# A change to a kernel

A Trainium2 kernel in raw Bass. Each change is traced through the code before it is run; then its result is given, and at the end why.

## The inputs

The reference program's inputs, by name, type and shape:

~~~text
x: float32 [32, 128, 256]
ctx_1024: float32 [32, 128, 256]
fside_BxSxS2_0: float32 [32, 128, 128]
mask_BxS2_ff1: float32 [32, 128]
L0_attn_Wq: float32 [256, 256]
L0_attn_Wk: float32 [256, 256]
L0_attn_Wv: float32 [256, 256]
L0_attn_Wo: float32 [256, 256]
L0_xattn_Wq: float32 [256, 256]
L0_xattn_bq: float32 [256]
L0_xattn_Wk: float32 [256, 256]
L0_xattn_bk: float32 [256]
L0_xattn_Wv: float32 [256, 256]
L0_xattn_bv: float32 [256]
L0_xattn_Wo: float32 [256, 256]
L0_xattn_bo: float32 [256]
L0_ffn_w_gate: float32 [1024, 256]
L0_ffn_w_up: float32 [1024, 256]
L0_ffn_w_down: float32 [256, 1024]
~~~

## The kernel

This version passes the check below. Parts that the changes do not touch are left out, as marked.

~~~python
from contextlib import ExitStack
import numpy as np
import concourse.bass as bass
from concourse import mybir
F32 = mybir.dt.float32
F32R = mybir.dt.float32r
F16 = mybir.dt.float16
BF16 = mybir.dt.bfloat16
ALU = mybir.AluOpType
ACT = mybir.ActivationFunctionType
AXX = mybir.AxisListType.X
P = 128
B, T, D = 32, 128, 256
H, DH = 16, 16
KT = D // P
INNER = 1024
IT = INNER // P
HG = 4
NG = H // HG
VW = DH + 1
SLOTS = 4
PART_OF_SLOT = {"q": (0, 0, 1, 1), "k": (0, 1, 0, 1)}
EPS = 1e-5
SCALE = DH ** -0.5
NEG = -1e30
MAGIC = 1.5 * 2.0 ** 23
QMAX = 127.0
GB = 4
NGRP = B // GB
LOOP_FIRST, LOOP_LAST = 1, B // 4 - 1
class Unit:
    def __init__(self, i, u):
        self.i, self.u = i, u
    def n(self, k=0, times=1):
        return self.i * (4 * times) + (self.u + k) * times
    def half(self, k, times):
        return self.i * (2 * times) + (self.u + k) // 2 * times
    def par(self, k=0):
        return (self.u + k) % 2
    def pair_par(self, k=0):
        return (self.u + k) // 2 % 2
    def has(self, k):
        return not isinstance(self.i, int) or 0 <= 4 * self.i + self.u + k < B
# ... lines 44 to 59 left out
def heads(ap):
    return ap.rearrange("p (h d) -> p h d", d=DH)
def over_heads(ap):
    return ap.unsqueeze(1).to_broadcast([ap.shape[0], HG, ap.shape[1]])
def setup_block(nc, m, a):
    with ExitStack() as ctx:
        def sb(name, shape, dt):
            return ctx.enter_context(nc.sbuf_tensor(name, shape, dt))
        def sem(name):
            return ctx.enter_context(nc.semaphore(name))
# ... lines 70 to 94 left out
        def _(sp):
            for n in ("gate", "up", "down"):
                sp.dma_start(raw[n][:, :].rearrange("p (k n) -> p k n", n=a[n].shape[1]),
                             a[n].rearrange("(k p) n -> p k n", p=P)).then_inc(ffn_loaded, 16)
        @block.scalar
        def _(act):
            for dst, src in loads:
                act.dma_start(dst, src).then_inc(loaded, 16)
            act.wait_ge(loaded, 16 * len(loads))
            nc.scalar.copy(m.ident[:, :], consts[:, 0:P]).then_inc(act_step, 1)
            nc.scalar.copy(m.ident_bf[:, :], consts[:, 0:P]).then_inc(act_step, 1)
            nc.scalar.copy(m.causal[:, :, :], consts[:, P:3 * P].rearrange("p (s t) -> p s t", s=2)).then_inc(act_step, 1)
            nc.scalar.copy(m.head_rows[:, :, :], sel_raw[:, :].rearrange("p (h t) -> p h t", t=P)).then_inc(act_step, 1)
            for n in ("wo1", "wo2"):
                nc.scalar.copy(m.split[n][0][:, :, :], m.wt[n][:, :, :]).then_inc(act_step, 1)
            act.wait_ge(act_step, 6)
        @block.gpsimd
        def _(pool):
            nc.gpsimd.memset(ones[:, :], 1.0).then_inc(ones_set, 1)
            nc.gpsimd.memset(m.minus_half[:, :], -0.5).then_inc(ones_set, 1)
            nc.gpsimd.memset(m.eps_col[:, :], EPS).then_inc(ones_set, 1)
            pool.wait_ge(ones_set, 3)
            for j, n in enumerate(("wo1", "wo2")):
                pool.wait_ge(act_step, 5 + j)
                nc.gpsimd.tensor_tensor(m.split[n][1][:, :, :], m.wt[n][:, :, :], m.split[n][0][:, :, :].bitcast(F32),
                                        ALU.subtract).then_inc(ones_set, 1)
            pool.wait_ge(ones_set, 5)
        @block.tensor
        def _(pe):
            pe.wait_ge(ones_set, 1)
            pe.wait_ge(sizes_done, 3)
            nc.tensor.matmul(m.bank[0][:, 0:3], ones[:, :], sizes[:, :], start=True, stop=True).then_inc(sums_done, 1)
        @block.vector
        def _(dve):
            dve.wait_ge(ffn_loaded, 48)
            for j, n in enumerate(("gate", "up", "down")):
                nc.vector.tensor_reduce(sizes[:, j:j + 1], raw[n][:, :], AXX, ALU.add,
                                        apply_absolute_value=True).then_inc(sizes_done, 1)
            dve.wait_ge(sums_done, 1)
            link(dve, nc.vector.tensor_scalar(m.mean_size[:, :], m.bank[0][:, 0:3], 1.0 / (INNER * D), 1e-5,
                                              ALU.mult, ALU.max), step, 1)
            link(dve, nc.vector.reciprocal(inv[:, :], m.mean_size[:, :]), step, 2)
            for j, n in enumerate(("gate", "up", "down")):
                r = raw[n][:, :]
                link(dve, nc.vector.tensor_scalar(r, r, inv[:, j:j + 1], MAGIC, ALU.mult, ALU.add), step, 3 + 3 * j)
                link(dve, nc.vector.tensor_scalar(r, r, MAGIC, 1.0, ALU.subtract, ALU.min), step, 4 + 3 * j)
                link(dve, nc.vector.tensor_scalar(m.ternary[n][:, :, :].rearrange("p k n -> p (k n)"), r, -1.0, None,
                                                  ALU.max), step, 5 + 3 * j)
            link(dve, nc.vector.tensor_scalar(m.gate_col[:, :], m.mean_size[:, 0:1], 0.5 / QMAX, None, ALU.mult), step, 12)
            link(dve, nc.vector.scalar_tensor_tensor(out=m.prod_col[:, :], in0=m.gate_col[:, :], scalar=1.0 / QMAX,
                                                in1=m.mean_size[:, 1:2], op0=ALU.mult, op1=ALU.mult), step, 13)
            link(dve, nc.vector.tensor_scalar(m.down_col[:, :], m.mean_size[:, 2:3], 1.0 / QMAX, None, ALU.mult), step, 14)
            dve.wait_ge(loaded, 16 * len(loads))
            link(dve, nc.vector.tensor_scalar(m.key_neg[:, :], m.key_neg[:, :], 0.0, NEG, ALU.is_equal, ALU.mult), step, 15)
            link(dve, nc.vector.tensor_scalar(m.key_col[:, :], m.key_col[:, :], 0.0, NEG, ALU.is_equal, ALU.mult), step, 16)
            link(dve, nc.vector.tensor_scalar(m.nan_col[:, :], m.nan_col[:, :], 0.0, 3e38, ALU.is_equal, ALU.mult), step, 17)
            link(dve, nc.vector.tensor_scalar(m.nan_col[:, :], m.nan_col[:, :], 3e38, 0.0, ALU.mult, ALU.mult), step, 18)
            for j in range(2):
                for v in (m.v_self, m.v_cross):
                    nc.vector.memset(v[j][:, :, :, 1, DH], 0.0)
                    nc.vector.memset(v[j][:, :, :, 0, DH], 1.0)
            nc.vector.memset(inv[:, 0:1], 0.0).then_inc(step, 1)
            dve.wait_ge(step, 19)
def projection_block(nc, m, a):
    with ExitStack() as ctx:
        def sb(name, shape, dt):
            return ctx.enter_context(nc.sbuf_tensor(name, shape, dt))
        def sem(name):
            return ctx.enter_context(nc.semaphore(name))
        TOK = GB * T
# ... lines 165 to 178 left out
        t_ps, ht_ready = sem("t_ps"), sem("ht_ready")
# ... lines 180 to 185 left out
        STORES = 8 * 16
# ... lines 187 to 195 left out
        def _(sp):
            def load(i, v):
                j = i * 2 + v
                sp.dma_start(m.x[:, bass.ts(j, GB), :], a["x"][bass.ts(j, GB)].rearrange("b t d -> t b d")).then_inc(x_in[v], 16)
                sp.dma_start(ctx_t[v][:, :, :], a["ctx_t"][:, bass.ts(j, TOK)].rearrange("(k p) t -> p k t", p=P)).then_inc(c_in[v], 16)
            def store(i, v):
                j = i * 2 + v
                sp.wait_ge(q_lo, j * 2 + 2)
                sp.wait_ge(k2_lo, j * 2 + 2)
                sp.wait_ge(k_lo, j * 2 + 2)
                for n in ("q1", "k1", "k2"):
                    for s in range(2):
                        sp.dma_start(m.scratch[n][s, :, bass.ts(j, TOK)].rearrange("(k p) t -> p k t", p=P),
                                     part[n][v][:, s, :, :]).then_inc(stored[v], 16)
                sp.wait_ge(v_lo, j * 2 + 2)
                sp.wait_ge(v2_lo, j * 2 + 2)
                for n, t in (("v1", m.v_self), ("v2", m.v_cross)):
                    sp.dma_start(m.scratch[n][bass.ts(j, GB)].rearrange("b t f -> t b f"),
                                 t[v][:, :, :, :, :].rearrange("p b h s d -> p b (h s d)")).then_inc(stored[v], 16)
            load(0, 0)
            load(0, 1)
            def unit(i, v, _):
                if not isinstance(i, int) or i < NGRP // 2 - 1:
                    sp.wait_ge(k2_ps, i * 4 + 2 * v + 2)
                    load(i + 1, v)
                store(i, v)
            over_groups(sp, unit)
            for v in range(2):
                sp.wait_ge(stored[v], STORES * NGRP // 2)
        @block.tensor
        def _(pe):
            def turn(i, v):
                j = i * 2 + v
                pe.wait_ge(h_ready, j + 1)
                wait(pe, ht_ready, j * 2)
                for k in range(KT):
                    for b in range(GB):
                        last = nc.tensor.transpose(m.bank[6 + k][:, b * T:(b + 1) * T],
                                                   h[v][:, b, k * P:(k + 1) * P], m.ident[:, :])
                    last.then_inc(t_ps, 1)
            def width_major(w, rhs, banks, done):
                for mt in range(KT):
                    for k in range(KT):
                        last = nc.tensor.matmul(m.bank[banks + mt][:, :], m.wt[w][:, k, mt * P:(mt + 1) * P],
                                                rhs[:, k, :], start=(k == 0), stop=(k == KT - 1))
                    last.then_inc(done, 1)
            def token_major(w, lhs, banks, done):
                for b in range(GB):
# ... lines 244 to 247 left out
                    if b % 2:
                        last.then_inc(done, 1)
            def unit(i, v, more):
                j = i * 2 + v
                pe.wait_ge(ht_ready, j * 2 + 2)
                wait(pe, k_lo, j * 2)
                width_major("wq1", h_t[v], 0, q_ps)
                pe.wait_ge(c_in[v], i * 16 + 16)
                wait(pe, v2_full, j * 2)
                width_major("wk2", ctx_t[v], 2, k2_ps)
                pe.wait_ge(q_lo, j * 2 + 2)
                width_major("wk1", h_t[v], 0, k_ps)
                wait(pe, v_lo, j * 2)
                token_major("wv1", h_t[v], 4, v_ps)
                if more:
                    turn(i + (v + 1) // 2, (v + 1) % 2)
                pe.wait_ge(k2_full, j * 2 + 2)
                token_major("wv2", k_full, 2, v2_ps)
# ... lines 266 to 268 left out
        def _(act):
            def turned(i, v):
                j = i * 2 + v
                for k in range(KT):
                    act.wait_ge(t_ps, j * 2 + k + 1)
                    nc.scalar.copy(h_t[v][:, k, :], m.bank[6 + k][:, :]).then_inc(ht_ready, 1)
            def unit(i, v, more):
                j = i * 2 + v
                wait(act, stored[v], i * STORES)
                for mt in range(KT):
                    act.wait_ge(q_ps, j * 2 + mt + 1)
                    nc.scalar.mul(part["q1"][v][:, 0, mt, :], m.bank[mt][:, :], SCALE).then_inc(q_hi, 1)
                wait(act, k2_lo, j * 2)
                for mt in range(KT):
                    act.wait_ge(k2_ps, j * 2 + mt + 1)
                    nc.scalar.activation(k_full[:, mt, :], m.bank[2 + mt][:, :], ACT.Identity,
                                         bias=m.bias_k[:, mt:mt + 1]).then_inc(k2_full, 1)
                for mt in range(KT):
                    act.wait_ge(k_ps, j * 2 + mt + 1)
                    nc.scalar.copy(part["k1"][v][:, 0, mt, :], m.bank[mt][:, :]).then_inc(k_hi, 1)
                for c in range(2):
                    act.wait_ge(v_ps, j * 2 + c + 1)
                    nc.scalar.copy(m.v_self[v][:, 2 * c:2 * c + 2, :, 0, 0:DH],
                                   m.bank[4 + c][:, :].rearrange("p (b h d) -> p b h d", h=H, d=DH)).then_inc(v_hi, 1)
                if more:
                    turned(i + (v + 1) // 2, (v + 1) % 2)
                for c in range(2):
                    act.wait_ge(v2_full, j * 2 + c + 1)
                    nc.scalar.copy(m.v_cross[v][:, 2 * c:2 * c + 2, :, 0, 0:DH],
                                   v_full[:, 2 * c:2 * c + 2, :].rearrange("p b (h d) -> p b h d", d=DH)).then_inc(v2_hi, 1)
            turned(0, 0)
            over_groups(act, unit)
# ... lines 301 to 357 left out
        def _(pool):
            def rsqrt(i, v):
                j = i * 2 + v
                pool.wait_ge(ve_ready, j + 1)
                nc.gpsimd.tensor_tensor(rstd[:, :], ve[:, :], m.minus_half[:, :], ALU.pow).then_inc(rs_ready, 1)
            def unit(i, v, more):
                j = i * 2 + v
                for mt in range(KT):
                    pool.wait_ge(k2_hi, j * 2 + mt + 1)
                    nc.gpsimd.tensor_tensor(part["k2"][v][:, 1, mt, :], k_full[:, mt, :], part["k2"][v][:, 0, mt, :],
                                            ALU.subtract).then_inc(k2_lo, 1)
                if more:
                    rsqrt(i + (v + 1) // 2, (v + 1) % 2)
                for c in range(2):
                    pool.wait_ge(v2_hi, j * 2 + c + 1)
                    nc.gpsimd.tensor_tensor(m.v_cross[v][:, 2 * c:2 * c + 2, :, 1, 0:DH],
                                            v_full[:, 2 * c:2 * c + 2, :].rearrange("p b (h d) -> p b h d", d=DH),
                                            m.v_cross[v][:, 2 * c:2 * c + 2, :, 0, 0:DH], ALU.subtract).then_inc(v2_lo, 1)
            rsqrt(0, 0)
            over_groups(pool, unit)
def attention_block(nc, m, a, cross):
    tag = "x" if cross else "s"
    qn, kn, vn, wo = ("q2", "k2", "v2", "wo2") if cross else ("q1", "k1", "v1", "wo1")
    DRAIN = 5 if cross else 2
    LN = 7 if cross else 2
    with ExitStack() as ctx:
        def sb(name, shape, dt):
            return ctx.enter_context(nc.sbuf_tensor(f"{tag}_{name}", shape, dt))
        def sem(name):
            return ctx.enter_context(nc.semaphore(f"{tag}_{name}"))
        s_bank, st_bank = m.bank[0:2], m.bank[2:4]
        y_bank, g_bank, u_bank, w_bank = m.bank[4:8]
        w_bf = w_bank[:, :].bitcast(BF16)
        ht_bf = u_bank[:, :].bitcast(BF16)
        mt_bf = (s_bank[0] if cross else u_bank)[:, :].bitcast(BF16)
        qs = [sb(f"q_stack{j}", [SLOTS * DH, H, 2 * T], F16) for j in range(2)]
        ks = [sb(f"k_stack{j}", [SLOTS * DH, H, 2 * T], F16) for j in range(2)]
        v = [sb(f"v{j}", [P, H, 2, VW], F16) for j in range(2)]
        neg_max = sb("neg_max", [P, H], F32)
        nm = sb("nm", [P, 2, H], BF16)
        nm_t = sb("nm_t", [2 * H, T], BF16)
        p_hi = sb("p_hi", [P, H, T], F16)
        p_lo = sb("p_lo", [P, H, T], F16)
        p_full = [sb(f"p_full{j}", [P, HG, T], F32) for j in range(2)]
        l_safe = sb("l_safe", [P, H], F32)
        l_inv = sb("l_inv", [P, H], F32)
        y = sb("y", [P, D], F32)
        yt_full = sb("yt_full", [P, KT, T], F32)
        yt_hi = sb("yt_hi", [P, KT, T], F32R)
        yt_lo = sb("yt_lo", [P, KT, T], F32R)
        stats = sb("stats", [P, 6], F32)
        mv = sb("mv", [P, 2], F32)
        ve = sb("ve", [P, 1], F32)
# ... lines 411 to 414 left out
        s_ready, max_done, nm_step, nm_ready = sem("s_ready"), sem("max_done"), sem("nm_step"), sem("nm_ready")
        mt_ps, mt_ready, st_ready, exp_done, pl_done = (
            sem("mt_ps"), sem("mt_ready"), sem("st_ready"), sem("exp_done"), sem("pl_done"))
        pv_done, y_step, y_ready, yt_ps, yt_mid, yt_ready, wo_done = (
            sem("pv_done"), sem("y_step"), sem("y_ready"), sem("yt_ps"), sem("yt_mid"), sem("yt_ready"), sem("wo_done"))
        pool_step = sem("pool_step")
        x_step, ve_ready, rs_ready, h_ready, ht_ps, ht_ready = (
            sem("x_step"), sem("ve_ready"), sem("rs_ready"), sem("h_ready"), sem("ht_ps"), sem("ht_ready"))
        if cross:
            raw_n = [sb(f"raw_n{j}", [P, T], F32) for j in range(2)]
# ... lines 425 to 461 left out
        def _(sp):
# ... lines 463 to 473 left out
            def unit(t):
                if cross and t.has(3):
                    sp.wait_ge(posn_ready, t.n(2))
                    load_raw("side", raw_n, rawn_in, t.n(3), t.par(3))
                if cross and t.has(2):
                    sp.wait_ge(post_mid, t.n(1))
                    load_raw("side_t", raw_t, rawt_in, t.n(2), t.par(2))
                if t.u % 2 and t.has(3):
                    sp.wait_ge(st_ready, t.n(1, NG))
                    load_stacks(t.half(3, 1), t.pair_par(3))
                if t.has(1) and t.has(-1):
                    sp.wait_ge(pv_done, t.n(0))
                    load_v(t.n(1), t.par(1))
                if not cross and t.u % 2 == 0 and t.has(-4):
                    sp.wait_ge(q_lo, t.half(-2, 1))
                    for s in range(2):
                        sp.dma_start(m.scratch["q2"][s, :, bass.ts(t.half(-4, 1), 2 * T)].rearrange("(k p) t -> p k t", p=P),
                                     q_part[t.pair_par(-4)][:, s, :, :]).then_inc(q_stored[t.pair_par(-4)], 16)
                if cross and t.has(-5):
                    sp.wait_ge(out_ready, t.n(-4))
                    sp.dma_start(a["out"][t.n(-5)], m.x[:, t.n(-5), :]).then_inc(out_done, 16)
# ... lines 495 to 510 left out
            else:
                for j in range(2):
                    sp.wait_ge(q_stored[j], 32 * (B // 4 + 1))
        @block.tensor
        def _(pe):
            def scores(t, k, g):
                bank, par, half = s_bank[g % 2], t.pair_par(k), t.par(k) * T
                wait(pe, max_done, t.n(k, NG) + g - (0 if cross and g == 1 else 1))
                if g == 0:
                    pe.wait_ge(stack_in[par], pair_count(t, k))
                    if cross:
                        wait(pe, mt_ready, t.n(k))
                    if cross:
                        pe.wait_ge(posn_ready, t.n(k + 1))
                if cross:
                    nc.tensor.matmul(bank[:, :], ident_r[:, :], over_heads(pos_n[t.par(k)][:, :]),
                                     start=True, stop=False, skip_group_check=True)
                else:
                    nc.tensor.matmul(bank[:, :], m.ident_bf[:, :], over_heads(m.causal[:, 0, :]),
                                     start=True, stop=False, skip_group_check=True)
                for j in range(HG):
                    hd = g * HG + j
                    last = nc.tensor.matmul(bank[:, j * T:(j + 1) * T], qs[par][:, hd, half:half + T],
                                            ks[par][:, hd, half:half + T], start=False, stop=(j == HG - 1),
                                            skip_group_check=True)
                last.then_inc(s_ready, 1)
            def pair_count(t, k):
                slots = 2 * SLOTS * 16
# ... lines 539 to 541 left out
            def turned_scores(t, g):
                bank, par, half = st_bank[g % 2], t.pair_par(), t.par() * T
                wait(pe, exp_done, t.n(0, NG) + g - 1)
                if g == 0:
                    pe.wait_ge(mt_ready, t.n(1))
                    if cross:
                        pe.wait_ge(post_ready, t.n(1))
                if cross:
                    nc.tensor.matmul(bank[:, :], ident_r[:, :], over_heads(pos_hi[t.par()][:, :]),
                                     start=True, stop=False, skip_group_check=True)
                    nc.tensor.matmul(bank[:, :], ident_r[:, :], over_heads(pos_lo[t.par()][:, :]),
                                     start=False, stop=False, skip_group_check=True)
                else:
                    nc.tensor.matmul(bank[:, :], m.ident_bf[:, :], over_heads(m.causal[:, 1, :]),
                                     start=True, stop=False, skip_group_check=True)
                for j in range(HG):
                    hd = g * HG + j
                    nc.tensor.matmul(bank[:, j * T:(j + 1) * T], m.head_rows[:, hd, :], nm_t[:, :],
                                     start=False, stop=False, skip_group_check=True)
                    last = nc.tensor.matmul(bank[:, j * T:(j + 1) * T], ks[par][:, hd, half:half + T],
                                            qs[par][:, hd, half:half + T], start=False, stop=(j == HG - 1),
                                            skip_group_check=True)
                last.then_inc(st_ready, 1)
            def turn_max(t, k):
                pe.wait_ge(nm_ready, t.n(k + 1))
                nc.tensor.transpose(mt_bf[0:2 * H, 0:T], nm[:, :, :].rearrange("p s h -> p (s h)"),
                                    m.ident_bf[:, :]).then_inc(mt_ps, 1)
            def weighted_values(t, k, g):
                pe.wait_ge(pl_done, t.n(k, NG) + g + 1)
                if g == 0:
                    pe.wait_ge(v_in[t.par(k)], t.half(k, 16) + 16)
                    wait(pe, y_ready, t.n(k))
                for j in range(HG):
                    hd = g * HG + j
                    out = y_bank[:, hd * VW:(hd + 1) * VW]
                    vh, vl = v[t.par(k)][:, hd, 0, :], v[t.par(k)][:, hd, 1, :]
                    nc.tensor.matmul(out, p_hi[:, hd, :], vh, start=True, stop=False)
                    nc.tensor.matmul(out, p_hi[:, hd, :], vl, start=False, stop=False)
                    last = nc.tensor.matmul(out, p_lo[:, hd, :], vh, start=False, stop=True)
                if g == NG - 1:
                    last.then_inc(pv_done, 1)
            def turn_y(t):
                pe.wait_ge(y_ready, t.n(0))
                if cross and t.has(-4):
                    pe.wait_ge(ct_ready, t.n(-3))
                elif not cross and t.has(-2):
                    pe.wait_ge(ht_ready, t.n(-1))
                for k in range(KT):
                    last = nc.tensor.transpose(w_bank[:, k * T:(k + 1) * T], y[:, k * P:(k + 1) * P], m.ident[:, :])
                last.then_inc(yt_ps, 1)
            def project(t):
                pe.wait_ge(yt_ready, t.n(0))
                products = [(y_part, w_part, k) for k in range(KT)
                            for y_part, w_part in ((yt_hi, 0), (yt_hi, 1), (yt_lo, 0))]
                for j, (y_part, w_part, k) in enumerate(products):
                    last = nc.tensor.matmul(w_bank[:, D:2 * D], y_part[:, k, :], m.split[wo][w_part][:, k, :],
                                            start=(j == 0), stop=(j == len(products) - 1))
                last.then_inc(wo_done, 1)
            def turn_h(t):
                pe.wait_ge(h_ready, t.n(-1))
                if cross and t.has(-3):
                    pe.wait_ge(c_done, t.n(-2, 2))
                for k in range(KT):
                    if cross:
                        last = nc.tensor.transpose(ht_bf[:, k * T:(k + 1) * T], hq[:, k * P:(k + 1) * P], m.ident_bf[:, :])
                    else:
                        last = nc.tensor.transpose(w_bank[:, k * T:(k + 1) * T], h[:, k * P:(k + 1) * P], m.ident[:, :])
                last.then_inc(ht_ps, 1)
            def cross_queries(t):
                pe.wait_ge(ht_ready, t.n(-1))
                if t.has(-5):
                    pe.wait_ge(q_full_ready, t.half(-3, 1))
                for mt in range(KT):
                    for k in range(KT):
                        last = nc.tensor.matmul(g_bank[:, mt * 2 * T:(mt + 1) * 2 * T],
                                                m.wt["wq2"][:, k, mt * P:(mt + 1) * P], h_t[t.pair_par(-3)][:, k, :],
                                                start=(k == 0), stop=(k == KT - 1))
                last.then_inc(q_ps, 1)
            def gate_up(t, j):
                if j == 0:
                    pe.wait_ge(ht_ready, t.n(-2))
                wait(pe, c_done, t.n(-3, 2) + j)
                for w, bank in (("gate", g_bank), ("up", u_bank)):
                    for k in range(KT):
                        last = nc.tensor.matmul(bank[:, :], hq_t[:, k, :], m.ternary[w][:, k, j * 512:(j + 1) * 512],
                                                start=(k == 0), stop=(k == KT - 1))
                last.then_inc(gu_ps, 1)
            def turn_c(t):
                pe.wait_ge(cq_ready, t.n(-3))
                if t.has(-2):
                    pe.wait_ge(x_step, t.n(-2, LN) + 1)
                for j in range(IT):
                    last = nc.tensor.transpose(w_bf[:, j * T:(j + 1) * T], cq[:, j * P:(j + 1) * P], m.ident_bf[:, :])
                last.then_inc(ct_ps, 1)
            def output_read(t):
                if cross and t.has(-5):
                    pe.wait_ge(out_ready, t.n(-4))
            def down(t):
                pe.wait_ge(ct_ready, t.n(-3))
                if t.has(1):
                    pe.wait_ge(max_done, t.n(2, NG))
                else:
                    wait(pe, out_ready, t.n(-4))
                for j in range(IT):
                    last = nc.tensor.matmul(s_bank[1][:, 0:D], cq_t[:, j, :], m.ternary["down"][:, j, :],
                                            start=(j == 0), stop=(j == IT - 1))
                last.then_inc(d_ps, 1)
            def self_unit(t):
                nxt, cur, prev = t.has(1), t.has(0), t.has(-1)
                if nxt:
                    scores(t, 1, 0)
                if cur:
                    turned_scores(t, 0)
                if prev:
                    weighted_values(t, -1, 2)
                if nxt:
                    scores(t, 1, 1)
                if cur:
                    turned_scores(t, 1)
                if prev:
                    weighted_values(t, -1, 3)
                if nxt:
                    scores(t, 1, 2)
                if cur:
                    turned_scores(t, 2)
                if t.has(-2):
                    turn_h(t)
                if nxt:
                    scores(t, 1, 3)
                if cur:
                    weighted_values(t, 0, 0)
                if prev:
                    turn_y(t)
                if cur:
                    turned_scores(t, 3)
                    weighted_values(t, 0, 1)
                if nxt:
                    turn_max(t, 1)
                if prev:
                    project(t)
                if t.u % 2 and t.has(-3):
                    cross_queries(t)
            def cross_unit(t):
                nxt, cur, prev = t.has(1), t.has(0), t.has(-1)
                if nxt:
                    scores(t, 1, 0)
                if cur:
                    turned_scores(t, 0)
                if prev:
                    weighted_values(t, -1, 3)
                if t.has(-3):
                    gate_up(t, 0)
                output_read(t)
                if nxt:
                    scores(t, 1, 1)
                if cur:
                    turned_scores(t, 1)
                if t.has(-4):
                    turn_c(t)
                if nxt:
                    scores(t, 1, 2)
                if cur:
                    weighted_values(t, 0, 0)
                if prev:
                    turn_y(t)
                if t.has(-3):
                    gate_up(t, 1)
                if nxt:
                    scores(t, 1, 3)
                if cur:
                    turned_scores(t, 2)
                    weighted_values(t, 0, 1)
                    turned_scores(t, 3)
                if prev:
                    project(t)
                if nxt:
                    turn_max(t, 1)
                if t.has(-2):
                    turn_h(t)
                if cur:
                    weighted_values(t, 0, 2)
                if t.has(-4):
                    down(t)
            if cross:
                pe.wait_ge(ident_ready, 1)
            first = Unit(0, -1)
            for g in range(NG):
                scores(first, 1, g)
            turn_max(first, 1)
            over_units(pe, cross_unit if cross else self_unit, DRAIN)
        @block.scalar
        def _(act):
            def maxima(t, k):
                act.wait_ge(mt_ps, t.n(k + 1))
                nc.scalar.copy(nm_t[:, :], mt_bf[0:2 * H, 0:T]).then_inc(mt_ready, 1)
            def exps(t, g):
                act.wait_ge(st_ready, t.n(0, NG) + g + 1)
                bank = st_bank[g % 2][:, :].rearrange("p (h t) -> p h t", t=T)
                nc.scalar.activation(p_hi[:, g * HG:(g + 1) * HG, :], bank, ACT.Exp)
                wait(act, pl_done, t.n(0, NG) + g - 1)
                nc.scalar.activation(p_full[g % 2][:, :, :], bank, ACT.Exp).then_inc(exp_done, 1)
            def turned_rows(t):
                act.wait_ge(ht_ps, t.n(-1))
                rows = ht_bf if cross else w_bank
                half = t.par(-2) * T
                dst = hq_t[:, :, :] if cross else h_t[t.pair_par(-2)][:, :, half:half + T]
                nc.scalar.copy(dst, rows[:, 0:D].rearrange("p (k t) -> p k t", t=T)).then_inc(ht_ready, 1)
            def turned_y(t):
                act.wait_ge(yt_ps, t.n(0))
                nc.scalar.copy(yt_full[:, :, :], w_bank[:, 0:D].rearrange("p (k t) -> p k t", t=T))
                nc.scalar.copy(yt_hi[:, :, :], w_bank[:, 0:D].rearrange("p (k t) -> p k t", t=T)).then_inc(yt_mid, 1)
            def gate_tanh(t, j):
                if j == 0:
                    act.wait_ge(gs_ready, t.n(-2))
                act.wait_ge(gu_ps, t.n(-3, 2) + j + 1)
                nc.scalar.activation(tanh[:, :], g_bank[:, :], ACT.Tanh,
                                     scale=gate_scale[t.par(-3)][:, :]).then_inc(th_done, 1)
            def scaled_rows(t):
                act.wait_ge(x_step, t.n(-1, LN))
                nc.scalar.activation(h_round[:, :], h[:, :], ACT.Copy, bias=MAGIC, scale=row_scale[:, :]).then_inc(hr_ready, 1)
            def rounded_rows(t):
                act.wait_ge(hr_ready, t.n(-1))
                nc.scalar.activation(hq[:, :], h_round[:, :], ACT.Copy, bias=-MAGIC).then_inc(h_ready, 1)
            def self_unit(t):
                nxt, cur, prev = t.has(1), t.has(0), t.has(-1)
                if cur:
                    exps(t, 0)
                    exps(t, 1)
                    exps(t, 2)
                if t.has(-2):
                    turned_rows(t)
                if prev:
                    turned_y(t)
                if cur:
                    exps(t, 3)
                if nxt:
                    maxima(t, 1)
                if t.u % 2 and t.has(-3):
                    act.wait_ge(q_full_ready, t.half(-1, 1))
                    act.wait_ge(q_stored[t.pair_par(-3)], stored_count(t))
                    nc.scalar.copy(q_part[t.pair_par(-3)][:, 0, :, :], q_full[:, :, :]).then_inc(q_hi, 1)
            def cross_unit(t):
                nxt, cur, prev = t.has(1), t.has(0), t.has(-1)
                if t.has(-4):
                    act.wait_ge(cr_ready, t.n(-3))
                    nc.scalar.activation(cq[:, :], c[:, :], ACT.Copy, bias=-MAGIC).then_inc(cq_ready, 1)
                if cur:
                    exps(t, 0)
                if t.has(-3):
                    gate_tanh(t, 0)
                if cur:
                    exps(t, 1)
                if t.has(-4):
                    act.wait_ge(ct_ps, t.n(-3))
                    nc.scalar.copy(cq_t[:, :, :], w_bf[:, :].rearrange("p (j t) -> p j t", t=T)).then_inc(ct_ready, 1)
                if prev:
                    turned_y(t)
                if t.has(-3):
                    gate_tanh(t, 1)
                if t.has(-2):
                    scaled_rows(t)
                if cur:
                    exps(t, 2)
                if t.has(-2):
                    rounded_rows(t)
                if cur:
                    exps(t, 3)
                if nxt:
                    maxima(t, 1)
                    side_lead(t, 1)
                if t.has(-2):
                    turned_rows(t)
            def side_lead(t, k):
                act.wait_ge(post_step, t.n(k + 1))
                wait(act, st_ready, t.n(k - 1, NG))
                nc.scalar.copy(pos_hi[t.par(k)][:, :], pos_full[:, :]).then_inc(post_mid, 1)
            def stored_count(t):
                return t.i * 32 + (t.u - 3) // 4 * 32 + 32
            if cross:
                side_lead(Unit(0, -1), 1)
            maxima(Unit(0, -1), 1)
            over_units(act, cross_unit if cross else self_unit, DRAIN)
        @block.vector
        def _(dve):
            def row_max(t, k, g):
                dve.wait_ge(s_ready, t.n(k, NG) + g + 1)
                if g == 0:
                    wait(dve, nm_ready, t.n(k))
                nc.vector.tensor_reduce(neg_max[:, g * HG:(g + 1) * HG],
                                        s_bank[g % 2][:, :].rearrange("p (h t) -> p h t", t=T), AXX, ALU.max,
                                        negate=True).then_inc(max_done, 1)
            def split_max(t, k):
                dve.wait_ge(max_done, t.n(k + 1, NG))
                nc.vector.tensor_copy(nm[:, 0, :], neg_max[:, :]).then_inc(nm_step, 1)
# ... lines 836 to 845 left out
            def normalise(t):
                dve.wait_ge(y_step, t.n(-1, 2) + 2)
                nc.vector.tensor_tensor(heads(y[:, :]), yv[:, :, 0:DH],
                                        l_inv[:, :].unsqueeze(2).to_broadcast([P, H, DH]), ALU.mult).then_inc(y_ready, 1)
            def residual(t):
                x = m.x[:, t.n(-1), :]
                dve.wait_ge(wo_done, t.n(0))
                if cross:
                    dve.wait_ge(bo_ready, t.n(0))
                    ins = nc.vector.scalar_tensor_tensor(out=x, in0=w_bank[:, D:2 * D], scalar=m.nan_col[:, bass.ds(t.n(-1), 1)],
                                                         in1=x, op0=ALU.add, op1=ALU.add)
                else:
                    ins = nc.vector.tensor_tensor(x, w_bank[:, D:2 * D], x, ALU.add)
                ins.then_inc(x_step, 1)
            def row_stats(t):
                nc.vector.bn_stats(stats[:, :], m.x[:, t.n(-2), :]).then_inc(x_step, 1)
            def row_moments():
                nc.vector.bn_aggr(mv[:, :], stats[:, :]).then_inc(ve_ready, 1)
            def next_rows(t):
                dve.wait_ge(rs_ready, t.n(-1))
                if cross:
                    wait(dve, h_ready, t.n(-2))
                ins = nc.vector.tensor_scalar(h[:, :], m.x[:, t.n(-2), :], mv[:, 0:1], rstd[:, :], ALU.subtract, ALU.mult)
                ins.then_inc(x_step if cross else h_ready, 1)
            def row_sizes(t):
                dve.wait_ge(x_step, t.n(-2, LN) + 3)
                nc.vector.tensor_reduce(act_scale[:, :], h[:, :], AXX, ALU.max, apply_absolute_value=True).then_inc(x_step, 1)
            def row_ranges(t):
                dve.wait_ge(x_step, t.n(-2, LN) + 4)
                nc.vector.tensor_scalar(amax[:, :], act_scale[:, :], 1e-5, None, ALU.max).then_inc(x_step, 1)
            def row_scales(t):
                dve.wait_ge(x_step, t.n(-2, LN) + 5)
                nc.vector.reciprocal(act_scale[:, :], amax[:, :]).then_inc(x_step, 1)
                nc.vector.tensor_scalar(gate_scale[t.par(-2)][:, :], amax[:, :], m.gate_col[:, :], None, ALU.mult)
                nc.vector.scalar_tensor_tensor(out=prod_scale[t.par(-2)][:, :], in0=amax[:, :], scalar=amax[:, :],
                                               in1=m.prod_col[:, :], op0=ALU.mult, op1=ALU.mult).then_inc(gs_ready, 1)
                dve.wait_ge(x_step, t.n(-2, LN) + 6)
                nc.vector.tensor_scalar(row_scale[:, :], act_scale[:, :], QMAX, None, ALU.mult).then_inc(x_step, 1)
            def gated_product(t, j):
                if j == 0:
                    wait(dve, cq_ready, t.n(-3))
                dve.wait_ge(th_done, t.n(-3, 2) + j + 1)
                link(dve, nc.vector.scalar_tensor_tensor(out=gated[:, :], in0=tanh[:, :], scalar=1.0, in1=g_bank[:, :],
                                                         op0=ALU.add, op1=ALU.mult), a_step, t.n(-3, 2) + j + 1)
                nc.vector.tensor_tensor(c[:, j * 512:(j + 1) * 512], gated[:, :], u_bank[:, :], ALU.mult).then_inc(c_done, 1)
# ... lines 891 to 916 left out
            def self_unit(t):
                nxt, prev, post = t.has(1), t.has(-1), t.has(-2)
                if post:
                    dve.wait_ge(x_step, t.n(-2, LN) + 1)
                if nxt:
                    row_max(t, 1, 0)
                if post:
                    row_stats(t)
                    dve.wait_ge(x_step, t.n(-2, LN) + 2)
                if nxt:
                    row_max(t, 1, 1)
                if post:
                    row_moments()
                if prev:
                    row_sums(t)
                    inverse_sums(t)
                    normalise(t)
                if post:
                    next_rows(t)
                if nxt:
                    row_max(t, 1, 2)
                    row_max(t, 1, 3)
                    split_max(t, 1)
                    split_rest(t, 1)
                if prev:
                    residual(t)
                if t.u % 2 and t.has(-3):
                    dve.wait_ge(q_ps, t.half(-1, 1))
                    wait(dve, q_lo, t.half(-3, 1))
                    for mt in range(KT):
                        ins = nc.vector.tensor_scalar(q_full[:, mt, :], g_bank[:, mt * 2 * T:(mt + 1) * 2 * T],
                                                      m.bias_q[:, mt:mt + 1], SCALE, ALU.add, ALU.mult)
                    ins.then_inc(q_full_ready, 1)
            def cross_unit(t):
                nxt, prev, post, ffn = t.has(1), t.has(-1), t.has(-2), t.has(-3)
                if nxt:
                    row_max(t, 1, 0)
                if post:
                    dve.wait_ge(x_step, t.n(-2, LN) + 1)
                if t.has(-5):
                    output(t)
                if post:
                    row_stats(t)
                    dve.wait_ge(x_step, t.n(-2, LN) + 2)
                if prev:
                    row_sums(t)
                if post:
                    row_moments()
                if prev:
                    inverse_sums(t)
                if nxt:
                    row_max(t, 1, 1)
                if prev:
                    normalise(t)
                if ffn:
                    gated_product(t, 0)
                if post:
                    next_rows(t)
                if nxt:
                    row_max(t, 1, 2)
                if post:
                    row_sizes(t)
                    row_ranges(t)
                    row_scales(t)
                if nxt:
                    row_max(t, 1, 3)
                    split_max(t, 1)
                if ffn:
                    gated_product(t, 1)
                if nxt:
                    split_rest(t, 1)
                if ffn:
                    product_size(t)
                    product_range(t)
                    product_inverse(t)
                    product_factors(t)
                    round_product(t)
                if prev:
                    residual(t)
            first = Unit(0, -1)
            if cross:
                nc.vector.tensor_copy(ident_r[:, :], m.ident[:, :]).then_inc(ident_ready, 1)
            for g in range(NG):
                row_max(first, 1, g)
            split_max(first, 1)
            split_rest(first, 1)
            over_units(dve, cross_unit if cross else self_unit, DRAIN)
        @block.gpsimd
        def _(pool):
            def side_rows(t, k):
                par = t.par(k)
                pool.wait_ge(rawn_in[par], t.half(k, 16) + 16)
                wait(pool, s_ready, t.n(k - 1, NG))
                nc.gpsimd.tensor_tensor(pos_n[par][:, :], raw_n[par][:, :], m.key_neg[:, bass.ts(t.n(k), T)],
                                        ALU.add).then_inc(posn_ready, 1)
            def side_turned(t, k):
                pool.wait_ge(rawt_in[t.par(k)], t.half(k, 16) + 16)
                nc.gpsimd.tensor_tensor(pos_full[:, :], raw_t[t.par(k)][:, :],
                                        m.key_col[:, bass.ds(t.n(k), 1)].to_broadcast([P, T]),
# ... lines 1016 to 1024 left out
            def add_bias(b):
                nc.gpsimd.tensor_tensor(m.x[:, b, :], m.x[:, b, :], m.bias_o[:, :], ALU.add).then_inc(bo_ready, 1)
            def rsqrt(t):
                pool.wait_ge(ve_ready, t.n(-1))
                nc.gpsimd.tensor_tensor(ve[:, :], mv[:, 1:2], m.eps_col[:, :], ALU.add).then_inc(pool_step, 1)
                pool.wait_ge(pool_step, t.n(-1))
                nc.gpsimd.tensor_tensor(rstd[:, :], ve[:, :], m.minus_half[:, 0:1], ALU.pow).then_inc(rs_ready, 1)
            def rests(t, g):
                pool.wait_ge(exp_done, t.n(0, NG) + g + 1)
                nc.gpsimd.tensor_tensor(p_lo[:, g * HG:(g + 1) * HG, :], p_full[g % 2][:, :, :],
                                        p_hi[:, g * HG:(g + 1) * HG, :], ALU.subtract).then_inc(pl_done, 1)
            def unit(t):
                cur = t.has(0)
                if t.has(-2):
                    rsqrt(t)
                if cur:
                    rests(t, 0)
                if cross and t.has(2):
                    side_rows(t, 2)
                if cur:
                    rests(t, 1)
                if t.has(-1):
                    turned_y_rest(t)
                if cross and t.has(1):
                    side_turned(t, 1)
                if cur:
                    if cross:
                        add_bias(t.n(0))
                    rests(t, 2)
                    rests(t, 3)
                if cross and t.has(1):
                    side_rest(t, 1)
                if not cross and t.u % 2 and t.has(-3):
                    pool.wait_ge(q_hi, t.half(-1, 1))
                    nc.gpsimd.tensor_tensor(q_part[t.pair_par(-3)][:, 1, :, :], q_full[:, :, :],
                                            q_part[t.pair_par(-3)][:, 0, :, :], ALU.subtract).then_inc(q_lo, 1)
# ... lines 1061 to 1067 left out
def build(nc, a):
    m = Memory()
    with ExitStack() as ctx:
        def sb(name, shape, dt):
            return ctx.enter_context(nc.sbuf_tensor(name, shape, dt))
        m.bank = [ctx.enter_context(nc.psum_tensor(f"bank{j}", [P, 512], F32)) for j in range(8)]
# ... lines 1074 to 1079 left out
        m.key_neg, m.key_col, m.nan_col = sb("key_neg", [P, B * T], F32), sb("key_col", [P, B], F32), sb("nan_col", [P, B], F32)
        m.ident, m.ident_bf = sb("ident", [P, P], F32), sb("ident_bf", [P, P], BF16)
        m.causal = sb("causal", [P, 2, T], BF16)
        m.head_rows = sb("head_rows", [2 * H, H, P], BF16)
        m.minus_half, m.eps_col = sb("minus_half", [P, GB], F32), sb("eps_col", [P, 1], F32)
        m.mean_size = sb("mean_size", [P, 3], F32)
# ... lines 1086 to 1088 left out
        m.scratch = {n: nc.dram_tensor("parts_" + n, (2, D, B * T), F16).ap() for n in ("q1", "k1", "q2", "k2")}
        m.scratch |= {n: nc.dram_tensor("parts_" + n, (B, T, H * 2 * VW), F16).ap() for n in ("v1", "v2")}
        setup_block(nc, m, a)
        projection_block(nc, m, a)
        attention_block(nc, m, a, cross=False)
        attention_block(nc, m, a, cross=True)
# ... lines 1095 to 1097 left out
    head_rows = (np.arange(2 * H)[:, None] % H == np.arange(H)[None, :]).astype(np.float32)
    return consts, np.repeat(head_rows, P, axis=1)
def kernel(x, ctx_1024, fside_BxSxS2_0, mask_BxS2_ff1, L0_attn_Wq, L0_attn_Wk, L0_attn_Wv, L0_attn_Wo,
# ... lines 1101 to 1104 left out
    consts, head_rows = constants()
# ... lines 1106 to 1120 left out
    a = {n[3:]: nc.dram_tensor(n, v.shape, mybir.dt.from_np(v.dtype), kind="ExternalInput").ap() for n, v in arrays.items()}
    a["out"] = nc.dram_tensor("out_x", (B, T, D), F32, kind="ExternalOutput").ap()
# ... lines 1123 to 1126 left out
~~~

## The check

Each version is built for the chip and then run in the instruction-level simulator with its race detector on. The run must end, and the outputs must be finite and agree with the reference within bounds. A version can fail by a data race, a semaphore race, a deadlock, NaN or inf, wrong values, a read of memory that it has not written, or a refusal by the build. The simulator fills memory that was never written with NaN and refuses most reads of bytes that still belong to an earlier tile.

## Change 1, to the kernel above

~~~diff
--- before.py
+++ after.py
@@ -395,7 +395,7 @@
         v = [sb(f"v{j}", [P, H, 2, VW], F16) for j in range(2)]
         neg_max = sb("neg_max", [P, H], F32)
         nm = sb("nm", [P, 2, H], BF16)
-        nm_t = sb("nm_t", [2 * H, T], BF16)
+        nm_t = [sb(f"nm_t{j}", [2 * H, T], BF16) for j in range(2)]
         p_hi = sb("p_hi", [P, H, T], F16)
         p_lo = sb("p_lo", [P, H, T], F16)
         p_full = [sb(f"p_full{j}", [P, HG, T], F32) for j in range(2)]
@@ -556,7 +556,7 @@
                                      start=True, stop=False, skip_group_check=True)
                 for j in range(HG):
                     hd = g * HG + j
-                    nc.tensor.matmul(bank[:, j * T:(j + 1) * T], m.head_rows[:, hd, :], nm_t[:, :],
+                    nc.tensor.matmul(bank[:, j * T:(j + 1) * T], m.head_rows[:, hd, :], nm_t[t.par()][:, :],
                                      start=False, stop=False, skip_group_check=True)
                     last = nc.tensor.matmul(bank[:, j * T:(j + 1) * T], ks[par][:, hd, half:half + T],
                                             qs[par][:, hd, half:half + T], start=False, stop=(j == HG - 1),
@@ -585,7 +585,7 @@
                 if cross and t.has(-4):
                     pe.wait_ge(ct_ready, t.n(-3))
                 elif not cross and t.has(-2):
-                    pe.wait_ge(ht_ready, t.n(-1))
+                    pe.wait_ge(x_step, t.n(-2, LN) + 1)
                 for k in range(KT):
                     last = nc.tensor.transpose(w_bank[:, k * T:(k + 1) * T], y[:, k * P:(k + 1) * P], m.ident[:, :])
                 last.then_inc(yt_ps, 1)
@@ -599,18 +599,20 @@
                 last.then_inc(wo_done, 1)
             def turn_h(t):
                 pe.wait_ge(h_ready, t.n(-1))
+                if not cross and t.has(-3):
+                    pe.wait_ge(ht_ready, t.n(-2))
+                if not cross and t.u % 2 == 0 and t.has(-4):
+                    pe.wait_ge(q_full_ready, t.half(-2, 1))
                 if cross and t.has(-3):
                     pe.wait_ge(c_done, t.n(-2, 2))
                 for k in range(KT):
                     if cross:
                         last = nc.tensor.transpose(ht_bf[:, k * T:(k + 1) * T], hq[:, k * P:(k + 1) * P], m.ident_bf[:, :])
                     else:
-                        last = nc.tensor.transpose(w_bank[:, k * T:(k + 1) * T], h[:, k * P:(k + 1) * P], m.ident[:, :])
+                        last = nc.tensor.transpose(g_bank[:, k * T:(k + 1) * T], h[:, k * P:(k + 1) * P], m.ident[:, :])
                 last.then_inc(ht_ps, 1)
             def cross_queries(t):
                 pe.wait_ge(ht_ready, t.n(-1))
-                if t.has(-5):
-                    pe.wait_ge(q_full_ready, t.half(-3, 1))
                 for mt in range(KT):
                     for k in range(KT):
                         last = nc.tensor.matmul(g_bank[:, mt * 2 * T:(mt + 1) * 2 * T],
@@ -664,14 +666,13 @@
                     scores(t, 1, 2)
                 if cur:
                     turned_scores(t, 2)
+                    weighted_values(t, 0, 0)
+                if prev:
+                    turn_y(t)
+                if nxt:
+                    scores(t, 1, 3)
                 if t.has(-2):
                     turn_h(t)
-                if nxt:
-                    scores(t, 1, 3)
-                if cur:
-                    weighted_values(t, 0, 0)
-                if prev:
-                    turn_y(t)
                 if cur:
                     turned_scores(t, 3)
                     weighted_values(t, 0, 1)
@@ -689,33 +690,34 @@
                     turned_scores(t, 0)
                 if prev:
                     weighted_values(t, -1, 3)
+                output_read(t)
+                if nxt:
+                    scores(t, 1, 1)
                 if t.has(-3):
                     gate_up(t, 0)
-                output_read(t)
-                if nxt:
-                    scores(t, 1, 1)
-                if cur:
-                    turned_scores(t, 1)
                 if t.has(-4):
                     turn_c(t)
+                if cur:
+                    turned_scores(t, 1)
                 if nxt:
                     scores(t, 1, 2)
                 if cur:
                     weighted_values(t, 0, 0)
+                if nxt:
+                    scores(t, 1, 3)
                 if prev:
                     turn_y(t)
                 if t.has(-3):
                     gate_up(t, 1)
-                if nxt:
-                    scores(t, 1, 3)
                 if cur:
                     turned_scores(t, 2)
                     weighted_values(t, 0, 1)
+                if nxt:
+                    turn_max(t, 1)
+                if cur:
                     turned_scores(t, 3)
                 if prev:
                     project(t)
-                if nxt:
-                    turn_max(t, 1)
                 if t.has(-2):
                     turn_h(t)
                 if cur:
@@ -733,7 +735,7 @@
         def _(act):
             def maxima(t, k):
                 act.wait_ge(mt_ps, t.n(k + 1))
-                nc.scalar.copy(nm_t[:, :], mt_bf[0:2 * H, 0:T]).then_inc(mt_ready, 1)
+                nc.scalar.copy(nm_t[t.par(k)][:, :], mt_bf[0:2 * H, 0:T]).then_inc(mt_ready, 1)
             def exps(t, g):
                 act.wait_ge(st_ready, t.n(0, NG) + g + 1)
                 bank = st_bank[g % 2][:, :].rearrange("p (h t) -> p h t", t=T)
@@ -742,7 +744,7 @@
                 nc.scalar.activation(p_full[g % 2][:, :, :], bank, ACT.Exp).then_inc(exp_done, 1)
             def turned_rows(t):
                 act.wait_ge(ht_ps, t.n(-1))
-                rows = ht_bf if cross else w_bank
+                rows = ht_bf if cross else g_bank
                 half = t.par(-2) * T
                 dst = hq_t[:, :, :] if cross else h_t[t.pair_par(-2)][:, :, half:half + T]
                 nc.scalar.copy(dst, rows[:, 0:D].rearrange("p (k t) -> p k t", t=T)).then_inc(ht_ready, 1)
@@ -768,10 +770,10 @@
                     exps(t, 0)
                     exps(t, 1)
                     exps(t, 2)
+                if prev:
+                    turned_y(t)
                 if t.has(-2):
                     turned_rows(t)
-                if prev:
-                    turned_y(t)
                 if cur:
                     exps(t, 3)
                 if nxt:
@@ -789,11 +791,11 @@
                     exps(t, 0)
                 if t.has(-3):
                     gate_tanh(t, 0)
-                if cur:
-                    exps(t, 1)
                 if t.has(-4):
                     act.wait_ge(ct_ps, t.n(-3))
                     nc.scalar.copy(cq_t[:, :, :], w_bf[:, :].rearrange("p (j t) -> p j t", t=T)).then_inc(ct_ready, 1)
+                if cur:
+                    exps(t, 1)
                 if prev:
                     turned_y(t)
                 if t.has(-3):
@@ -804,10 +806,11 @@
                     exps(t, 2)
                 if t.has(-2):
                     rounded_rows(t)
+                if nxt:
+                    maxima(t, 1)
                 if cur:
                     exps(t, 3)
                 if nxt:
-                    maxima(t, 1)
                     side_lead(t, 1)
                 if t.has(-2):
                     turned_rows(t)
@@ -968,18 +971,21 @@
                     row_max(t, 1, 1)
                 if prev:
                     normalise(t)
+                if post:
+                    next_rows(t)
                 if ffn:
                     gated_product(t, 0)
                 if post:
-                    next_rows(t)
+                    row_sizes(t)
                 if nxt:
                     row_max(t, 1, 2)
                 if post:
-                    row_sizes(t)
                     row_ranges(t)
+                if nxt:
+                    row_max(t, 1, 3)
+                if post:
                     row_scales(t)
                 if nxt:
-                    row_max(t, 1, 3)
                     split_max(t, 1)
                 if ffn:
                     gated_product(t, 1)
@@ -1035,10 +1041,12 @@
                                         p_hi[:, g * HG:(g + 1) * HG, :], ALU.subtract).then_inc(pl_done, 1)
             def unit(t):
                 cur = t.has(0)
-                if t.has(-2):
+                if cross and t.has(-2):
                     rsqrt(t)
                 if cur:
                     rests(t, 0)
+                if not cross and t.has(-2):
+                    rsqrt(t)
                 if cross and t.has(2):
                     side_rows(t, 2)
                 if cur:
~~~

### Trace

1. Hunks in order, with n = unit number.
- `nm_t` becomes two [32, 128] BF16 tiles. `turned_scores` reads `nm_t[t.par()]`.
- Self `turn_y` waits on `x_step` instead of `ht_ready`.
- Self `turn_h` writes `g_bank` instead of `w_bank` and gains waits on `ht_ready` and `q_full_ready`. `cross_queries` loses its `q_full_ready` wait.
- Self PE order: `weighted_values(0,0)`, `turn_y`, `scores(1,3)`, `turn_h`.
- Cross PE order: `gate_up(0)` after `scores(1,1)`, `turn_c` before `turned_scores(1)`, `scores(1,3)` before `turn_y`, `turn_max` before `turned_scores(3)`.
- ACT: `maxima` writes `nm_t[t.par(k)]`. Self `turned_rows` reads `g_bank`, after `turned_y`. In cross the `cq_t` copy precedes `exps(1)` and `maxima` precedes `exps(3)`.
- Cross DVE: `next_rows` before `gated_product(0)`, with the `row_*` calls spread between maxima.
- Self Pool: `rsqrt` after `rests(0)`.

2. `nm_t` slots. The lead-in `maxima(Unit(0,-1),1)` has par (−1+1)%2 = 0, and unit 0 reads slot 0. At n=5 `maxima` writes slot 0 for unit 6 while `turned_scores(5,3)` may be reading slot 1. Slot 0 was last read by `turned_scores(4,3)`, which is before `turn_max` of n=5 on PE. The Trainium skill's TensorE page says matmuls complete in program order, so `mt_ps` covers those reads. With runtime i, 4i is even, so dropping i from the parity is sound. The new tile costs 256 bytes per partition, and the total cannot be formed from the printed lines.

3. Does self `turn_y` still find `w_bank` free? `x_step` rises twice per unit: `residual` for row m makes 2m+1, `row_stats` makes 2m+2. At n=2 the wait is 1, at n=10 it is 17, at n=32 it is 61. These are the residuals of rows 0, 8 and 30, each issued one unit earlier. Only DVE increments `x_step`, and it waits for (n−2)*2+1 and +2 around each step, so no other increment can stand in. That residual waited on `wo_done`, whose `project` waited on `yt_ready`. The body of `turned_y_rest` is left out, but its part in that chain is unaltered. The transposed h no longer lives in this bank, so the old `ht_ready` wait protects nothing here.

4. `g_bank` in self has two reader kinds: ACT `turned_rows`, and DVE filling `q_full`.
- `turned_rows` at n brings `ht_ready` to n−1. `turn_h` at n waits n−2, so the previous copy is finished. At n=3 that is 1, at n=33 it is 31.
- `cross_queries` at n=3 brings one `q_full_ready`. `turn_h` at n=4 waits `half(-2,1)` = 1. At n=6 it waits 2, from n=5; at n=32 it waits 15, from n=31.
- Odd `turn_h` has no such wait, but the even unit before it already waited for the latest query product.

5. Was the wait removed from `cross_queries` needed? At n=5 it asked for `half(-3,1)` = 1, exactly what `turn_h` at n=4 waited for earlier on PE. At n=33 it asked for 15, met at n=32. Before overwriting all 512 columns, it waits `ht_ready` n−1, so the ACT read of this unit's transposes has ended. DVE then waits `q_ps`. No two engines meet in this bank.

6. Could the `q_full_ready` wait form a cycle? DVE fills `q_full` at the end of an odd unit, before any next-unit work. It needs `q_ps` and the older `q_lo` two units back, neither needing the following `turn_h`. No cycle.

7. `h` in self is overwritten by `next_rows` without an explicit wait for its transpose. Up to n=30 `row_max` waits for scores issued after the previous `turn_h`. At n=31 and 32, `row_sums` follows `pv_done`, raised by `weighted_values(-1,3)` in that PE unit (the `row_sums` body is left out, and it is unchanged). At n=33, DVE has passed `residual` at n=32, waiting on `project`, which is still after `turn_h`.

8. Self Pool: `rsqrt` behind `rests(0)` needs `exp_done` 4n+1, hence `turned_scores(0)`, issued after only `scores(1,0)`. DVE holds at `next_rows`, but it has done maxima 0 and 1. PE `scores(1,2)` needs maximum 0 and `scores(1,3)` needs maxima 0 and 1. `turn_h` needs `next_rows`, with `row_max(1,2)` only behind it. ACT reaches `turned_y` after exps(2); its PE source `turned_scores(2)` is issued already. `yt_full` is safe to rewrite, since exps(2) waited for `pl_done` 4n+1, after the previous rest on Pool. At n=32 the `x_step` chain covers it.

9. Cross, middle unit n=10. `output_read` waits `out_ready` 6, from DVE after `row_max(1,0)`; it still precedes `scores(1,1)` into `s_bank[1]`. `gate_up(0)` waits `ht_ready` 8 and `c_done` 14, both from unit 9. `turn_c` waits `cq_ready` 7 and `x_step` 57, the residual from unit 9. ACT needs `turn_c` before exps(1), and PE now issues it before `turned_scores(1)`. The orders match.

10. DVE in cross: `next_rows` waits `rs_ready`, whose `rsqrt` is first in the Pool unit, and `h_ready` 8, so `h` was consumed. `gated_product(0)` waits for tanh from `gate_up(0)`, already issued. `gate_up(1)` waits `c_done` 15, which needs that product only. `row_max(1,3)` needs `scores(1,3)`, now ahead of `gate_up(1)`, so `row_scales` is reachable before `gated_product(1)`. The `x_step` order remains 3 (`next_rows`), 4, 5, 6, 7, with matching waits; each operand they share is written and read on DVE behind those waits.

11. Cross `turn_max` writes `s_bank[0]`. It waits `nm_ready` 12, after all four maxima. `split_rest` follows `gated_product(1)`, fed by `gate_tanh(1)`, ahead of `scaled_rows` on ACT. `maxima` waits only `mt_ps`, issued before `turned_scores(3)`; exps(3) follows on both queues. Could exps(3) be delayed so that PE starves beforehand? `weighted_values(0,1)` needs `pl_done` 42 from exps(1), and `turned_scores(3)` needs `exp_done` 42, so no. The next `scores(1,0)` waits `mt_ready` 12, closing the ACT read of the bank.

12. Drain in cross: at n=31 no scores or maxima run, and `down` waits `out_ready` 27 for `s_bank[1]`. At n=34 `turn_c` has no `x_step` wait, but the last residual was covered at n=33 by `x_step` 218. `down` at n=33 waited `ct_ready`, closing the `w_bank` read. `p_hi` group 3 is read by `weighted_values(-1,3)` before `turned_scores(3)`, so exps(3) cannot overtake it.

13. No fault is left. The riskiest new access is the self block's `turn_h` into `g_bank`, closed by `pe.wait_ge(ht_ready, t.n(-2))` and, on even units, `pe.wait_ge(q_full_ready, t.half(-2, 1))`. The early `maxima` is closed by the second `nm_t` slot. The residual doubt is in the left-out helpers and the SBUF total. The forecast is a pass.

Verdict before the run: it passes the check (chance of passing: 90 in 100).

### Result

The version passed the check.

## Why change 1 passed

A near version failed with a data race:

~~~text
PsumBankConflict: PSUM bank conflict (core 0): PE WRITE(bank5) and the earlier Activation READ(bank5) both use PSUM bank 5, partitions 0-31, and nothing orders them: the earlier instruction is Activation instruction #517 and engine PE is only synchronized with Activation instructions through #516.
Prior Instruction I-3602 : ACT TensorCopy wait:S[s_ht_ps]>=31 out=[dt.float32@s_h_t1_set:[[512, 128], [256, 2], [1, 128]]] in=[dt.float32@bank5_set:[[512, 128], [1, 256]]]  update:S[s_ht_ready]++1
[cut]
~~~

From that version to this one:

~~~diff
--- before.py
+++ after.py
@@ -600,4 +600,6 @@
             def turn_h(t):
                 pe.wait_ge(h_ready, t.n(-1))
+                if not cross and t.has(-3):
+                    pe.wait_ge(ht_ready, t.n(-2))
                 if not cross and t.u % 2 == 0 and t.has(-4):
                     pe.wait_ge(q_full_ready, t.half(-2, 1))
~~~

The riskiest new access is the self block's `turn_h`, which now transposes into `g_bank`, bank 5, while ACT's `turned_rows` may still be reading the previous row there. `pe.wait_ge(ht_ready, t.n(-2))` keeps it right.

The near version lacks only that wait. Its message names an ACT read of bank 5 after `s_ht_ps` >= 31, which is `turned_rows` at n=32. The PE write is likely `turn_h` at n=33, where the missing wait asks for `ht_ready` 31.

Other waits cover the read earlier. In a middle unit, `maxima` follows `turned_rows` on ACT, and the next `turned_scores` waits on `mt_ready`. At n=32, `weighted_values(t, -1, 3)` needs `exps(3)` of n=31, which follows that unit's `turned_rows`.

At n=33 neither remains, and the `q_full_ready` wait runs only on even units. `project` at n=32 covers ACT only through `turned_y`, which now stands before `turned_rows`; that fits PE being synchronized through #516 and not #517.

Before the change, the transposes used `w_bank`, and `cross_queries` waited on `ht_ready` before writing `g_bank`. The message and the Trainium skill's PSUM page give the rule: two engines must not use one bank and quadrant unordered. The skill adds that the chip does not arbitrate.

The trace in hindsight. The forecast was right. Step 4 decided it: it found the ACT reader of `g_bank` and closed it with the `ht_ready` wait, 31 at n=33. It did not show that n=33 is where the other orderings run out; the near run does. The recounts hold, among them `q_full_ready` 15 at n=32, `x_step` 61, 57 and 218, and `exp_done` 42.

Steps 3, 7, 8 and 11 lean partly on left-out bodies: `turned_y_rest`, `row_sums` with its `pv_done` wait, and `split_rest`. The pass settles for the simulator the doubts about those helpers and the SBUF total. A chip was not run.

To carry over. When a PE write moves to another PSUM bank and an ACT read moves later in its queue, check the drain units one by one: waits on other work that ordered the pair in middle units may no longer run there, and where nothing else orders the pair, add a wait for the bank's reader.
